# A change to a kernel

A Trainium2 kernel in raw Bass. Each change is traced through the code before it is run; then its result is given, and at the end why.

## The inputs

From the reference program:

~~~python
kernel_name = 'mk_perceiver_d2_seqx_r4_a836a7'
~~~

The reference program's inputs, by name, type and shape:

~~~text
x: float32 [4, 256, 256]
ctx_1024: float32 [4, 4096, 256]
mask_1x1xSxS2_fk1: float32 [1, 1, 256, 4096]
L0_xattn_wq: float32 [256, 256]
L0_xattn_bq: float32 [256]
L0_xattn_wk: float32 [256, 256]
L0_xattn_bk: float32 [256]
L0_xattn_wv: float32 [256, 256]
L0_xattn_bv: float32 [256]
L0_xattn_wo: float32 [256, 256]
L0_xattn_bo: float32 [256]
L0_attn_Wqk: float32 [256, 256]
L0_attn_Wv: float32 [256, 256]
L0_attn_Wo: float32 [256, 256]
L0_attn_tau: float32 [16, 1, 1]
L0_ffn_Wg: float32 [256, 8]
L0_ffn_W_in: float32 [8, 256, 1024]
L0_ffn_W_out: float32 [8, 512, 256]
L1_xattn_Wq: float32 [256, 512]
L1_xattn_Wk: float32 [256, 512]
L1_xattn_Wv: float32 [256, 512]
L1_xattn_Wo: float32 [512, 256]
L1_xattn_bo: float32 [256]
L1_attn_norm_w: float32 [256]
L1_attn_Wq: float32 [256, 256]
L1_attn_Wk: float32 [256, 128]
L1_attn_Wv: float32 [256, 128]
L1_attn_Wo: float32 [256, 256]
L1_attn_gate: float32 []
L1_attn_log_temperature: float32 []
L1_ffn_w1: float32 [1024, 256]
L1_ffn_b1: float32 [1024]
L1_ffn_w2: float32 [256, 1024]
L1_ffn_b2: float32 [256]
~~~

## The kernel

This version passes the check below. Parts that the changes do not touch are left out, as marked.

~~~python
from contextlib import ExitStack, contextmanager
import concourse.bass as bass
from concourse import mybir
F32 = mybir.dt.float32
BF16 = mybir.dt.bfloat16
U32 = mybir.dt.uint32
ALU = mybir.AluOpType
ACT = mybir.ActivationFunctionType
AX = mybir.AxisListType
P = 128
D = 256
KT = D // P
B = 4
S = 256
QT = S // P
N = B * S
NT = N // P
S2 = 4096
CH = 512
TPC = CH // P
PAIRS = S2 // CH // 2
UNITS = 16
NEG = -1.0e30
LOWEST = -3.0e38
MAGIC = 12582912.0
class Ctx:
    def __init__(self, nc):
        self.nc = nc
        self.stack = None
        self.held = []
    def sem(self, name):
        self.held.append(self.stack.enter_context(self.nc.semaphore(name)))
        return self.held[-1]
    @contextmanager
    def stage(self):
        with ExitStack() as self.stack:
            yield
            with self.nc.Block() as block:
                @block.gpsimd
                def _(pool):
                    for held in self.held:
                        pool.sem_clear(held)
            self.held = []
def constants(c, ident, identb, ones, x_in, x_rows, tag):
    nc = c.nc
    cleared, made, copied = c.sem(tag + "cleared"), c.sem(tag + "made"), c.sem(tag + "copied")
    with nc.Block() as block:
        @block.gpsimd
        def _(pool):
            pool.memset(ident[:], 0.0).then_inc(cleared, 1)
            pool.memset(ones[:], 1.0).then_inc(cleared, 1)
            pool.wait_ge(cleared, 2)
            pool.affine_select(out=ident[:], in_=ident[:], compare_op=ALU.not_equal, fill=1.0, base=0,
                               pattern=[[-1, P]], channel_multiplier=1).then_inc(made, 1)
            pool.wait_ge(made, 1)
            pool.tensor_copy(identb[:], ident[:]).then_inc(made, 1)
        @block.sync
        def _(sp):
            sp.dma_start(x_rows.ap(), x_in.rearrange("b s d -> (b s) d")).then_inc(copied, 16)
            sp.wait_ge(copied, 16)
def layer_norm(c, x_rows, xn, xnT, ident, tag):
# ... lines 62 to 64 left out
    with ExitStack() as s:
        x = s.enter_context(nc.sbuf_tensor(tag + "x", [P, NT, D], F32))
        st = s.enter_context(nc.sbuf_tensor(tag + "st", [P, NT, 6], F32))
        mv = s.enter_context(nc.sbuf_tensor(tag + "mv", [P, NT, 2], F32))
        var = s.enter_context(nc.sbuf_tensor(tag + "var", [P, NT], F32))
        std = s.enter_context(nc.sbuf_tensor(tag + "std", [P, NT], F32))
        r = s.enter_context(nc.sbuf_tensor(tag + "r", [P, 5, NT], F32))
        ps = [s.enter_context(nc.psum_tensor(f"{tag}ps{i}", [P, 512], F32)) for i in range(8)]
        block = s.enter_context(nc.Block())
        @block.sync
        def _(sp):
            sp.dma_start(x[:], x_rows.ap().rearrange("(t p) d -> p t d", p=P)).then_inc(x_loaded, 16)
        @block.vector
        def _(dve):
# ... lines 79 to 101 left out
        def _(pe):
            for t in range(NT):
                pe.wait_ge(normed, t + 1)
                for k in range(KT):
                    mm = pe.transpose(ps[t][:, k * P:(k + 1) * P], xn[:, t, k * P:(k + 1) * P], ident[:])
                mm.then_inc(turned, 1)
        @block.scalar
        def _(act):
            act.wait_ge(stats, 2 * NT + 1)
            act.activation(std[:], var[:], ACT.Sqrt).then_inc(root, 1)
            for t in range(NT):
                act.wait_ge(turned, t + 1)
                act.activation(xnT[:, :, t * P:(t + 1) * P],
                               ps[t][:, 0:D].rearrange("p (k n) -> p k n", k=KT), ACT.Copy).then_inc(kept, 1)
            act.wait_ge(kept, NT)
def split_queries(c, xnT, w_q, b_q, scale, HD, qs, tag):
    nc = c.nc
    G = HD // P
    w_loaded, q_ready, q_cut, q_left, q_stored = (c.sem(tag + n) for n in
                                                  ("w_loaded", "q_ready", "q_cut", "q_left", "q_stored"))
    with ExitStack() as s:
        w = s.enter_context(nc.sbuf_tensor(tag + "w", [P, KT, HD], F32))
        bias = s.enter_context(nc.sbuf_tensor(tag + "bias", [P, G], F32))
        q = s.enter_context(nc.sbuf_tensor(tag + "q", [P, G, N], F32))
        rest = s.enter_context(nc.sbuf_tensor(tag + "rest", [P, G, N], F32))
        parts = s.enter_context(nc.sbuf_tensor(tag + "parts", [P, 3, G, N], BF16))
        ps = [s.enter_context(nc.psum_tensor(f"{tag}ps{i}", [P, 512], F32)) for i in range(8)]
# ... lines 129 to 132 left out
        def _(sp):
            sp.dma_start(w[:], w_q.rearrange("(k p) n -> p k n", p=P)).then_inc(w_loaded, 16)
            if b_q is not None:
                sp.dma_start(bias[:], b_q.rearrange("(g p) -> p g", p=P),
                             allow_slow_non_contiguous=True).then_inc(w_loaded, 16)
            for i, part_of in enumerate((1, 3, 4)):
                sp.wait_ge(q_cut, part_of * G)
                sp.dma_start(qs.ap()[i].rearrange("(g p) n -> p g n", p=P), parts[:, i]).then_inc(q_stored, 16)
            sp.wait_ge(q_stored, 48)
        @block.tensor
        def _(pe):
            pe.wait_ge(w_loaded, loads)
            for g in range(G):
                for half in range(halves):
                    for k in range(KT):
                        mm = pe.matmul(ps[(g * halves + half) % 8][:], w[:, k, g * P:(g + 1) * P],
                                       xnT[:, k, half * 512:(half + 1) * 512], start=k == 0, stop=k == KT - 1)
                    mm.then_inc(q_ready, 1)
        @block.scalar
        def _(act):
            act.wait_ge(w_loaded, loads)
            for g in range(G):
                for half in range(halves):
                    act.wait_ge(q_ready, g * halves + half + 1)
                    act.activation(q[:, g, half * 512:(half + 1) * 512], ps[(g * halves + half) % 8][:],
                                   ACT.Identity, bias=bias[:, g:g + 1] if b_q is not None else 0.0).then_inc(q_left, 1)
# ... lines 159 to 174 left out
def scale_mask(c, mask, bias_qk, bias_kq, ident, tag):
    nc = c.nc
    loaded, scaled, turned, kept, stored = (c.sem(tag + n) for n in ("loaded", "scaled", "turned", "kept", "stored"))
    KEYS = S2 // P
    with ExitStack() as s:
        m = s.enter_context(nc.sbuf_tensor(tag + "m", [P, QT, S2], F32))
        mT = s.enter_context(nc.sbuf_tensor(tag + "mT", [P, KEYS, S], F32))
        ps = [s.enter_context(nc.psum_tensor(f"{tag}ps{i}", [P, 512], F32)) for i in range(8)]
        block = s.enter_context(nc.Block())
        @block.sync
        def _(sp):
            for i in range(QT):
                sp.dma_start(m[:, i], mask[0, 0].rearrange("(i p) k -> p i k", p=P)[:, i]).then_inc(loaded, 16)
            sp.wait_ge(scaled, QT)
            sp.dma_start(bias_qk.ap().rearrange("(i p) k -> p i k", p=P), m[:]).then_inc(stored, 16)
            sp.wait_ge(kept, KEYS // 2)
            sp.dma_start(bias_kq.ap().rearrange("(t p) q -> p t q", p=P), mT[:]).then_inc(stored, 16)
            sp.wait_ge(stored, 32)
        @block.vector
        def _(dve):
            dve.wait_ge(loaded, 16 * QT)
            for i in range(QT):
                dve.tensor_scalar(m[:, i], m[:, i], -1.0e9, None, ALU.mult).then_inc(scaled, 1)
        @block.tensor
        def _(pe):
            pe.wait_ge(scaled, QT)
            for t in range(KEYS):
                if t % 2 == 0 and t >= 16:
                    pe.wait_ge(kept, t // 2 - 7)
                for i in range(QT):
                    at = (t % 2) * S + i * P
                    mm = pe.transpose(ps[t // 2 % 8][:, at:at + P], m[:, i, t * P:(t + 1) * P], ident[:])
                mm.then_inc(turned, 1)
        @block.scalar
        def _(act):
            for t in range(0, KEYS, 2):
                act.wait_ge(turned, t + 2)
                act.activation(mT[:, t:t + 2, :], ps[t // 2 % 8][:].rearrange("p (t q) -> p t q", t=2),
                               ACT.Copy).then_inc(kept, 1)
def cross_attention(c, H, ctx, w_k, b_k, w_v, qs, k_rows, v_rows, o_rows, sum_rows, bias_qk, bias_kq, short,
# ... lines 215 to 217 left out
    small = H == 16
    dh = 16 if small else 64
    HD = H * dh
    G = HD // P
    VW = dh + 1 if small else dh
    HV = H * VW
    VU = G
    TPV = TPC // VU
    UM = H * QT
    SETS = H * TPC // 4
    HS = 4 if small else 2
    TS = 4 // HS
    SLOT_K, SLOT_Q = (0, 0, 1, 1, 0, 2), (0, 1, 0, 1, 2, 0)
    KQ = 6 * dh if small else P
    NPARTS = 3 if small else 2
    ND = 6 if small else 4
    NDQ = 6 if small else 8
    NDO = 1 if small else 2
    ONE, M0, S0 = 16, 2 * UM, 2 * SETS
    def sem(n):
        return c.sem(tag + n)
    w_loaded, ones_set, ones_put = sem("w_loaded"), sem("ones_set"), sem("ones_put")
    ctx_in, q_in, max_in, o_out, k_out = sem("ctx_in"), sem("q_in"), sem("max_in"), sem("o_out"), sem("k_out")
    bias_in, keys_in, v_out, v_in, biasT_in = ([sem(f"{n}{u}") for u in range(2)] for n in
                                               ("bias_in", "keys_in", "v_out", "v_in", "biasT_in"))
    ctx_turned, ctxT_kept = sem("ctx_turned"), sem("ctxT_kept")
    k_made, k_kept, k_half, k_rest, k_cut2, k_cut3 = (sem(n) for n in
                                                      ("k_made", "k_kept", "k_half", "k_rest", "k_cut2", "k_cut3"))
    v_made, v_kept = sem("v_made"), sem("v_kept")
    scored, reduced, folded, best_reset = sem("scored"), sem("reduced"), sem("folded"), sem("best_reset")
    negated, max_turned, max_cut = sem("negated"), sem("max_turned"), sem("max_cut")
    out_reset, set_scored, biased, probs, used = (sem(n) for n in ("out_reset", "set_scored", "biased", "probs", "used"))
    summed, sums_made, o_kept = sem("summed"), sem("sums_made"), sem("o_kept")
    LOADS = 32 if b_k is None else 48
    def choose(eng, run):
        if short is None:
            run(0)
        else:
            last_only = eng.value_load(short[0:1, 0:1], min_val=0, max_val=1)
            with eng.If(last_only == 1):
                run(PAIRS - 1)
            with eng.Else():
                run(0)
    settled = {n: sem("settled_" + n) for n in ("sp", "dve", "pe")}
    def settle(eng, n):
        eng.sem_inc(settled[n], 1)
    with ExitStack() as s:
        def sb(n, shape, dt=F32):
            return s.enter_context(nc.sbuf_tensor(tag + n, shape, dt))
        keys = sb("keys", [P, PAIRS, 2 * UNITS, CH], BF16)
        query = sb("query", [P, H if small else 3 * H, S], BF16)
        ctx_sb = sb("ctx_sb", [P, TPC, D])
# ... lines 270 to 272 left out
        v_stage = [sb(f"v_stage{u}", [P, TPV, H, VW]) for u in range(2)]
# ... lines 274 to 288 left out
        bank = [s.enter_context(nc.psum_tensor(f"{tag}bank{i}", [P, 512], F32)) for i in range(4)]
        duo = [s.enter_context(nc.psum_tensor(f"{tag}duo{i}", [P, 1024], F32)) for i in range(2)]
# ... lines 291 to 293 left out
        def _(sp):
# ... lines 295 to 309 left out
            def run(lo):
                PAIRS_RUN = PAIRS - lo
                CHUNKS = 2 * PAIRS_RUN
                with sp.Fori(0, B) as b:
                    sp.wait_ge(o_kept, b + ONE)
                    mine = bass.ds(b * S, S)
                    if small:
                        for i, part in enumerate(SLOT_Q):
                            sp.dma_start(query[i * dh:(i + 1) * dh, :, :],
                                         qs.ap()[part, :, mine].rearrange("(h d) q -> d h q", d=dh)).then_inc(q_in, 16)
                    else:
                        for part in range(2):
                            for row in (0, dh):
                                sp.dma_start(query[row:row + dh, part * H:(part + 1) * H, :],
                                             qs.ap()[part, :, mine].rearrange("(h d) q -> d h q", d=dh)).then_inc(q_in, 16)
                        for odd in range(2):
                            for top, part in ((0, 0 if odd else 2), (dh, 2 if odd else 0)):
                                sp.dma_start(query[top:top + dh, 2 * H + odd:3 * H:2, :],
                                             qs.ap()[part, :, mine].rearrange("(h o d) q -> o d h q", d=dh, o=2)[odd]
                                             ).then_inc(q_in, 16)
                    def load_ctx(p, u):
                        sp.wait_ge(ctx_turned, b * CHUNKS + (p - lo) * 2 + (u + ONE))
                        sp.dma_start(ctx_sb[:], ctx[bass.ds(b, 1), bass.ds(p * 2 * CH + u * CH, CH), :]
                                     .rearrange("b (t k) c -> k (b t) c", k=P)).then_inc(ctx_in, 16)
                    def load_bias(p, u):
                        if masked:
                            sp.wait_ge(reduced, (b * CHUNKS + (p - lo) * 2) * UM + (u * UM - UM + M0))
                            settle(sp, "sp")
                            sp.dma_start(bias[u][:], bias_qk.ap()[:, bass.ds(p * 2 * CH + u * CH, CH)]
                                         .rearrange("(i q) k -> q i k", q=P)).then_inc(bias_in[u], 16)
                    def store_chunk(p, u):
                        n = b * CHUNKS + (p - lo) * 2
                        sp.wait_ge(k_cut2, n * G + (u + 1) * G)
                        sp.wait_ge(k_cut3, n * G + (u + 1) * G)
                        if small:
                            sp.dma_start(k_rows.ap()[u].rearrange("i (g k) n -> k i g n", k=P), kparts[:]).then_inc(k_out, 16)
                            sp.wait_ge(k_out, n * 16 + (u * 16 + 16))
                            for i, part in enumerate(SLOT_K):
                                sp.dma_start(keys[i * dh:(i + 1) * dh, bass.ds(p, 1), u * UNITS:(u + 1) * UNITS, :]
                                             .rearrange("d p h n -> d (p h) n"),
                                             k_rows.ap()[u, part].rearrange("(h d) n -> d h n", d=dh)).then_inc(keys_in[u], 16)
                        else:
                            for part in range(2):
                                for odd in range(2):
                                    to, at = dh * (1 - odd), u * UNITS + 2 * odd + part
                                    sp.dma_start(keys[to:to + dh, bass.ds(p, 1), at:(u + 1) * UNITS:4, :]
                                                 .rearrange("d p h n -> d (p h) n"),
                                                 kparts[dh * odd:dh * odd + dh, part]).then_inc(keys_in[u], 16)
                        for v in range(VU):
                            sp.wait_ge(v_kept, n * VU + (u * VU + v + 1 + ONE))
                            rows = bass.ds(b * S2 + p * 2 * CH + (u * CH + v * TPV * P), TPV * P)
                            sp.dma_start(v_rows.ap()[rows, :].rearrange("(t k) c -> k t c", k=P),
                                         v_stage[v % 2][:].rearrange("p t h w -> p t (h w)")).then_inc(v_out[v % 2], 16)
                    def pair(p, last):
                        load_ctx(p, 1)
                        store_chunk(p, 0)
                        load_bias(p, 1)
                        if not last:
                            load_ctx(p + 1, 0)
                        store_chunk(p, 1)
                        if not last:
                            load_bias(p + 1, 0)
# ... lines 372 to 381 left out
                    for i in range(2):
                        sp.wait_ge(v_out[i], b * (CHUNKS * VU * 8) + (CHUNKS * VU * 8 + ONE))
                    settle(sp, "sp")
                    with sp.Fori(lo, PAIRS) as p:
                        n = b * CHUNKS + (p - lo) * 2
                        for u in range(2):
                            sp.wait_ge(used, n * SETS + (u * SETS - SETS + S0))
                            rows = bass.ds(b * S2 + p * 2 * CH + u * CH, CH)
                            sp.dma_start(value[u][:], v_rows.ap()[rows, :].rearrange("(t k) c -> k t c", k=P)).then_inc(v_in[u], 16)
                            if masked:
                                sp.dma_start(biasT[u][:], bias_kq.ap()[bass.ds(p * 2 * CH + u * CH, CH), :]
                                             .rearrange("(t k) q -> k t q", k=P)).then_inc(biasT_in[u], 16)
                    sp.wait_ge(o_kept, b + 1 + ONE)
                    sp.dma_start(o_rows.ap()[bass.ds(b, 1)].rearrange("b p n -> (b p) n"), slot[0]).then_inc(o_out, 16)
                    if not small:
                        sp.dma_start(sum_rows.ap()[bass.ds(b, 1)].rearrange("b p n -> (b p) n"), slot[1]).then_inc(o_out, 16)
            choose(sp, run)
            sp.wait_ge(o_out, B * NDO * 16)
        @block.gpsimd
        def _(pool):
            if small:
                pool.memset(work[96:128, 0:2048].bitcast(BF16), 1.0).then_inc(ones_set, 1)
                for u in range(2):
                    pool.wait_ge(ones_set, u + 1)
                    pool.memset(v_stage[u][:], 1.0).then_inc(ones_set, 1)
            else:
                pool.memset(onesb[:], 1.0).then_inc(ones_set, 1)
# ... lines 409 to 411 left out
            def run(lo):
                PAIRS_RUN = PAIRS - lo
                CHUNKS = 2 * PAIRS_RUN
                with pool.Fori(0, B) as b:
                    with pool.Fori(lo, PAIRS) as p:
                        for u in range(2):
                            m = (b * CHUNKS + (p - lo) * 2) * G + u * G
                            def third_part(g):
                                pool.wait_ge(k_cut2, m + (g + 1))
                                if not small:
                                    pool.wait_ge(k_rest, m + (g + 2 + ONE if g < G - 1 else G + ONE))
                                pool.tensor_tensor(kparts[:, NPARTS - 1, g], rest[g % 2], kparts[:, NPARTS - 2, g],
                                                   ALU.subtract).then_inc(k_cut3, 1)
                            for g in range(G):
# ... lines 426 to 428 left out
                                else:
# ... lines 430 to 436 left out
                                    pool.tensor_tensor(rest[g % 2][odd], kf[g % 2][odd],
                                                       keys[odd, bass.ds(p, 1), u * UNITS + 4 * g + 2, :].rearrange("d p n -> d (p n)"),
                                                       ALU.subtract).then_inc(k_rest, 1)
                                if g >= 1:
# ... lines 441 to 446 left out
        def _(act):
            act.sem_inc(v_kept, ONE)
            act.sem_inc(o_kept, ONE)
            if not masked:
# ... lines 451 to 455 left out
            def run(lo):
                PAIRS_RUN = PAIRS - lo
                CHUNKS = 2 * PAIRS_RUN
                with act.Fori(0, B) as b:
                    with act.Fori(lo, PAIRS) as p:
                        for u in range(2):
                            n = b * CHUNKS + (p - lo) * 2
                            def second_part(g):
                                act.wait_ge(k_rest, n * G + (u * G + g + 1 + ONE))
                                act.activation(kparts[:, NPARTS - 2, g], rest[g % 2], ACT.Copy).then_inc(k_cut2, 1)
                            act.wait_ge(ctx_turned, n + (u + 1 + ONE))
                            for k in range(KT):
                                ins = act.activation(ctxT[:, k, :], bank[k][:], ACT.Copy)
                            ins.then_inc(ctxT_kept, 1)
                            if u == 1:
                                act.wait_ge(keys_in[0], (b * PAIRS_RUN + (p - lo)) * (ND * 16) + ND * 16)
                            else:
                                act.wait_ge(keys_in[1], (b * PAIRS_RUN + (p - lo)) * (ND * 16) + ONE)
                            for g in range(G):
                                act.wait_ge(k_made, n * G + (u * G + g + 1))
                                act.wait_ge(k_rest, n * G + (u * G + g - 1 + ONE))
                                shifted = bk[:, g:g + 1] if b_k is not None else 0.0
                                act.activation(kf[g % 2], bank[2 + g % 2][:], ACT.Identity, bias=shifted)
                                if small:
                                    act.activation(kparts[:, 0, g], bank[2 + g % 2][:], ACT.Identity,
                                                   bias=shifted).then_inc(k_kept, 1)
                                else:
                                    for odd in range(2):
                                        rows = slice(odd * dh, odd * dh + dh)
                                        for slab in range(2):
                                            at = u * UNITS + 4 * g + 2 * odd + slab
                                            ins = act.activation(keys[rows, bass.ds(p, 1), at, :].rearrange("d p n -> d (p n)"),
                                                                 bank[2 + g % 2][rows, :], ACT.Copy)
                                    ins.then_inc(k_kept, 1)
                                if g >= 1:
                                    second_part(g - 1)
                            second_part(G - 1)
                            for v in range(VU):
                                act.wait_ge(v_made, n * VU + (u * VU + v + 1))
                                act.wait_ge(v_out[v % 2], n * (VU * 8) + ((u * VU // 2 + v // 2) * 16 + ONE))
                                act.activation(v_stage[v % 2][:, :, :, 0:dh],
                                               bank[v % 2][:].rearrange("p (t h w) -> p t h w", t=TPV, h=H),
                                               ACT.Copy).then_inc(v_kept, 1)
                    with act.Fori(lo, PAIRS) as p:
                        for i in range(2 * SETS):
                            m = (b * CHUNKS + (p - lo) * 2) * SETS
                            if masked:
                                act.wait_ge(biased, m + (i + 1 + S0))
                                act.activation(slot[i % 4], slot[i % 4], ACT.Exp).then_inc(probs, 1)
                            else:
                                act.wait_ge(set_scored, m + (i + 1))
                                act.wait_ge(used, m + (i - 3 + S0))
                                act.wait_ge(summed, m * TS + ((i - 3) * TS + S0))
# ... lines 509 to 521 left out
        def _(dve):
# ... lines 523 to 527 left out
            def run(lo):
                PAIRS_RUN = PAIRS - lo
                CHUNKS = 2 * PAIRS_RUN
                with dve.Fori(0, B) as b:
# ... lines 532 to 559 left out
                    dve.tensor_tensor(neg_parts[:, 2, :], neg_rest[:], neg_parts[:, 1, :], ALU.subtract).then_inc(max_cut, 1)
                    dve.wait_ge(v_kept, b * (CHUNKS * VU) + (CHUNKS * VU + ONE))
                    dve.memset(bank[0][:], 0.0)
                    ins = dve.memset(bank[1][:], 0.0)
# ... lines 564 to 591 left out
        def _(pe):
# ... lines 593 to 598 left out
            def run(lo):
                PAIRS_RUN = PAIRS - lo
                CHUNKS = 2 * PAIRS_RUN
                with pe.Fori(0, B) as b:
                    def counted(p):
                        return b * CHUNKS + (p - lo) * 2
                    def turn(p, u):
                        n = counted(p)
                        pe.wait_ge(ctx_in, n * 16 + (u * 16 + 16))
                        pe.wait_ge(v_kept, n * VU + (u * VU + ONE))
                        for k in range(KT):
                            for t in range(TPC):
                                mm = pe.transpose(bank[k][:, t * P:(t + 1) * P], ctx_sb[:, t, k * P:(k + 1) * P], ident[:])
                        mm.then_inc(ctx_turned, 1)
                    def make_keys(p, u, g):
                        n = counted(p)
                        pe.wait_ge(ctxT_kept, n + (u + 1))
                        if g >= 2:
                            pe.wait_ge(k_kept, n * G + (u * G + g - 1))
                        for k in range(KT):
                            mm = pe.matmul(bank[2 + g % 2][:], wk[:, k, g * P:(g + 1) * P], ctxT[:, k, :],
                                           start=k == 0, stop=k == KT - 1)
                        mm.then_inc(k_made, 1)
                    def make_values(p, u, v):
                        n = counted(p)
                        if v >= 2:
                            pe.wait_ge(v_kept, n * VU + (u * VU + v - 1 + ONE))
                        for t in range(TPV):
                            for k in range(KT):
                                at = (v * TPV + t) * P
                                mm = pe.matmul(bank[v % 2][:, t * HD:(t + 1) * HD], ctxT[:, k, at:at + P], wv[:, k, :],
                                               start=k == 0, stop=k == KT - 1)
                        mm.then_inc(v_made, 1)
                    def score(p, u, i):
# ... lines 633 to 638 left out
                        if small:
                            mm = pe.matmul(quad[i % 4], query[0:KQ, h, q],
                                           keys[0:KQ, bass.ds(p, 1), u * UNITS + h, :].rearrange("k p n -> k (p n)"),
                                           start=True, stop=True)
                        else:
                            for x, (tile, slab) in enumerate(((0, 0), (1, 0), (2, 1))):
                                mm = pe.matmul(quad[i % 4], query[:, tile * H + h, q],
                                               keys[:, bass.ds(p, 1), u * UNITS + 2 * h + slab, :].rearrange("k p n -> k (p n)"),
                                               start=x == 0, stop=x == 2)
                        mm.then_inc(scored, 1)
                    STEPS = "tkkvv" if small else "tkkvkvkvv"
                    GAP = 2 if small else 1
                    def make(p, u, x):
                        if x < len(STEPS):
                            g = STEPS[:x].count(STEPS[x])
                            if STEPS[x] == "t":
                                turn(p, u)
                            elif STEPS[x] == "k":
                                make_keys(p, u, g)
                            else:
                                make_values(p, u, g)
                    def score_chunk(p, u, after):
                        for i in range(UM):
                            score(p, u, i)
                            if after is not None and i % GAP == 0:
                                make(*after, i // GAP)
                    for x in range(len(STEPS)):
                        make(lo, 0, x)
                    pe.wait_ge(q_in, b * (NDQ * 16) + NDQ * 16)
# ... lines 668 to 725 left out
def project_heads(c, H, o_rows, sum_rows, b_v, w_o, b_o, x_rows, ones, tag):
    nc = c.nc
    small = H == 16
# ... lines 729 to 732 left out
    W = 4 * S
    with ExitStack() as s:
        def sb(n, shape, dt=F32):
            return s.enter_context(nc.sbuf_tensor(tag + n, shape, dt))
# ... lines 737 to 747 left out
        ps = [s.enter_context(nc.psum_tensor(f"{tag}ps{i}", [P, 512], F32)) for i in range(8)]
        block = s.enter_context(nc.Block())
        NW = 9 if small else 2
        @block.sync
        def _(sp):
            sp.dma_start(o[:], o_rows.ap().rearrange("b p n -> p b n")).then_inc(o_in, 16)
            if not small:
                sp.dma_start(sums[:], sum_rows.ap().rearrange("b p n -> p b n")).then_inc(o_in, 16)
            sp.dma_start(bo[:], b_o.rearrange("(a n) -> a n", a=1)).then_inc(w_in, 16)
            if small:
# ... lines 758 to 764 left out
            else:
                sp.dma_start(wo[:], w_o.rearrange("(g p) n -> p g n", p=P)).then_inc(w_in, 16)
            sp.dma_start(x[:], x_rows.ap().rearrange("(t p) d -> p t d", p=P)).then_inc(x_in, 16)
            sp.wait_ge(added, NT)
            sp.dma_start(x_rows.ap().rearrange("(t p) d -> p t d", p=P), x[:]).then_inc(stored, 16)
            sp.wait_ge(stored, 16)
        @block.gpsimd
        def _(pool):
            if small:
                pool.memset(wo[:], 0.0).then_inc(cleared, 1)
                pool.memset(bv[:], 0.0).then_inc(cleared, 1)
                pool.memset(pick[:], 0.0).then_inc(cleared, 1)
                pool.wait_ge(cleared, 3)
                view = pick[:].rearrange("k (j d) -> k j d", j=4)
                pool.affine_select(out=view, in_=view, compare_op=ALU.not_equal, fill=1.0, base=-16,
                                   pattern=[[-32, 4], [0, 32]], channel_multiplier=1).then_inc(chosen, 1)
# ... lines 781 to 824 left out
def channel_attention(c, xnT, w_qk, w_v, w_o, tau, x_rows, ident, ones, tag):
    nc = c.nc
    DH = 16
    w_in, picks, tau_col = c.sem(tag + "w_in"), c.sem(tag + "picks"), c.sem(tag + "tau_col")
    qk_made, qk_kept, v_made, v_kept = (c.sem(tag + n) for n in ("qk_made", "qk_kept", "v_made", "v_kept"))
    gram_made, step, norms, exped, mixed, mix_kept = (c.sem(tag + n) for n in
                                                     ("gram_made", "step", "norms", "exped", "mixed", "mix_kept"))
    x_in, projected, added, stored = (c.sem(tag + n) for n in ("x_in", "projected", "added", "stored"))
    GB = B * KT
    with ExitStack() as s:
        def sb(n, shape, dt=F32):
            return s.enter_context(nc.sbuf_tensor(tag + n, shape, dt))
# ... lines 837 to 850 left out
        ps = [s.enter_context(nc.psum_tensor(f"{tag}ps{i}", [P, 512], F32)) for i in range(8)]
        block = s.enter_context(nc.Block())
        @block.sync
        def _(sp):
            for w, src in ((wqk, w_qk), (wv, w_v), (wo, w_o)):
                sp.dma_start(w[:], src.rearrange("(k p) n -> p k n", p=P)).then_inc(w_in, 16)
            sp.dma_start(tau_sb[:], tau.rearrange("h a b -> h (a b)")).then_inc(w_in, 16)
            sp.dma_start(x[:], x_rows.ap().rearrange("(t p) d -> p t d", p=P)).then_inc(x_in, 16)
            sp.wait_ge(added, NT)
            sp.dma_start(x_rows.ap().rearrange("(t p) d -> p t d", p=P), x[:]).then_inc(stored, 16)
            sp.wait_ge(stored, 16)
        @block.gpsimd
        def _(pool):
            pool.memset(pick[:], 1.0).then_inc(picks, 1)
            pool.wait_ge(picks, 1)
            pool.affine_select(out=pick[:], in_=pick[:], compare_op=ALU.is_ge, fill=0.0, base=0,
                               pattern=[[1, D]], channel_multiplier=-DH).then_inc(picks, 1)
            pool.wait_ge(picks, 2)
            pool.affine_select(out=pick[:], in_=pick[:], compare_op=ALU.is_ge, fill=0.0, base=DH - 1,
                               pattern=[[-1, D]], channel_multiplier=DH).then_inc(picks, 1)
        @block.tensor
        def _(pe):
# ... lines 873 to 884 left out
            for i in range(KT * 2):
                if i >= 2:
                    pe.wait_ge(v_kept, i - 1)
                for k in range(KT):
                    mm = pe.matmul(ps[4 + i % 2][:], wv[:, k, i // 2 * P:(i // 2 + 1) * P],
# ... lines 890 to 902 left out
            mm.then_inc(norms, 1)
            pe.wait_ge(v_kept, 2 * KT)
            for i in range(GB):
                if i >= 4:
# ... lines 907 to 918 left out
        def _(act):
# ... lines 920 to 922 left out
            for i in range(KT * 2):
                act.wait_ge(v_made, i + 1)
                act.activation(vT[:, i // 2, i % 2 * 512:i % 2 * 512 + 512], ps[4 + i % 2][:], ACT.Copy).then_inc(v_kept, 1)
            act.wait_ge(step, 11)
            for i in range(GB):
# ... lines 928 to 979 left out
def route(c, xnT, w_g, gate, ones, onesb, tag):
    nc = c.nc
    E = 8
    CAP = 320
    w_in, built, logits, step, exped, counted = (c.sem(tag + n) for n in
                                                 ("w_in", "built", "logits", "step", "exped", "counted"))
    with ExitStack() as s:
        def sb(n, shape, dt=F32):
            return s.enter_context(nc.sbuf_tensor(tag + n, shape, dt))
# ... lines 989 to 1000 left out
        ps = [s.enter_context(nc.psum_tensor(f"{tag}ps{i}", [P, 512], F32)) for i in range(2)]
        block = s.enter_context(nc.Block())
        @block.sync
        def _(sp):
            sp.dma_start(wg[:], w_g.rearrange("(k p) n -> p k n", p=P)).then_inc(w_in, 16)
        @block.gpsimd
        def _(pool):
            pool.memset(upto[:], 1.0).then_inc(built, 1)
            pool.memset(onesb[:], 1.0).then_inc(built, 1)
            for e in range(E):
                pool.memset(iota[:, e:e + 1], float(e)).then_inc(built, 1)
            pool.wait_ge(built, 2 + E)
            pool.affine_select(out=upto[:], in_=upto[:], compare_op=ALU.is_ge, fill=0.0, base=0,
                               pattern=[[1, P]], channel_multiplier=-1).then_inc(built, 1)
# ... lines 1015 to 1030 left out
        def _(act):
            act.wait_ge(step, 3)
            act.activation(pr[:], lg[:], ACT.Exp).then_inc(exped, 1)
        @block.vector
        def _(dve):
            def wide(a, n=NT):
                return a.unsqueeze(2).broadcast_to([P, n, E])
# ... lines 1038 to 1092 left out
def experts(c, xnT, gate, w_in_all, w_out_all, x_rows, tag):
    nc = c.nc
    E, F = 8, 512
    FT = F // P
    HALVES = N // 512
    ONE = 16
# ... lines 1099 to 1101 left out
    with ExitStack() as s:
        def sb(n, shape, dt=F32):
            return s.enter_context(nc.sbuf_tensor(tag + n, shape, dt))
# ... lines 1105 to 1109 left out
        ps = [s.enter_context(nc.psum_tensor(f"{tag}ps{i}", [P, 512], F32)) for i in range(8)]
        block = s.enter_context(nc.Block())
        TH = 512 // P
        OUTS = HALVES * TH
        HIDS = HALVES * FT
        @block.sync
        def _(sp):
            sp.dma_start(x[:], x_rows.ap().rearrange("(t p) d -> p t d", p=P)).then_inc(x_in, 16)
            with sp.Fori(0, E // 2) as e:
                for u in range(2):
                    sp.wait_ge(out_made, e * (2 * OUTS) + (u * OUTS - OUTS + 2 * OUTS))
                    sp.dma_start(win[u][:], w_in_all[bass.ds(e * 2 + u, 1)].rearrange("e (k p) n -> p (e k) n", p=P)).then_inc(win_in[u], 16)
                    sp.dma_start(wout[u][:], w_out_all[bass.ds(e * 2 + u, 1)].rearrange("e (k p) n -> p (e k) n", p=P)).then_inc(wout_in[u], 16)
            sp.wait_ge(added, E * OUTS + ONE)
            sp.dma_start(x_rows.ap().rearrange("(t p) d -> p t d", p=P), x[:]).then_inc(stored, 16)
            sp.wait_ge(stored, 16)
        @block.tensor
# ... lines 1127 to 1153 left out
        def _(act):
            with act.Fori(0, E // 2) as e:
                for i in range(2 * HIDS):
                    act.wait_ge(hidden, e * (2 * HIDS) + (i + 1))
                    act.wait_ge(gated, e * (2 * HIDS) + (i - 1 + ONE))
                    act.activation(ga[i % 2][:], ps[2 * (i % 2)][:], ACT.Gelu).then_inc(gelued, 1)
# ... lines 1160 to 1181 left out
def refine_root(dve, step, at, var, root, tmp):
    dve.reciprocal(tmp[:, 0], root).then_inc(step, 1)
    dve.wait_ge(step, at + 1)
    dve.tensor_tensor(tmp[:, 1], tmp[:, 0], tmp[:, 0], ALU.mult).then_inc(step, 1)
    dve.wait_ge(step, at + 2)
    dve.tensor_tensor(tmp[:, 2], tmp[:, 1], var, ALU.mult).then_inc(step, 1)
    dve.wait_ge(step, at + 3)
    dve.tensor_scalar(tmp[:, 1], tmp[:, 2], -0.5, 1.5, ALU.mult, ALU.add).then_inc(step, 1)
    dve.wait_ge(step, at + 4)
    dve.tensor_tensor(tmp[:, 3], tmp[:, 1], tmp[:, 0], ALU.mult).then_inc(step, 1)
def self_attention(c, xn, xnT, norm_w, w_q, w_k, w_v, w_o, gate, log_t, x_rows, ident, ones, tag):
    nc = c.nc
    H, KV, DH = 4, 2, 64
    NQK = (H + KV) * DH
    w_in, x_in, step, rooted, spread, scaled = (c.sem(tag + n) for n in
                                               ("w_in", "x_in", "step", "rooted", "spread", "scaled"))
# ... lines 1198 to 1202 left out
    with ExitStack() as s:
        def sb(n, shape, dt=F32):
            return s.enter_context(nc.sbuf_tensor(tag + n, shape, dt))
# ... lines 1206 to 1222 left out
        duo = [s.enter_context(nc.psum_tensor(f"{tag}duo{i}", [P, 1024], F32)) for i in range(3)]
        mixp = s.enter_context(nc.psum_tensor(tag + "mixp", [P, 512], F32))
        outp = s.enter_context(nc.psum_tensor(tag + "outp", [P, 512], F32))
        block = s.enter_context(nc.Block())
        @block.sync
        def _(sp):
# ... lines 1229 to 1238 left out
            sp.dma_start(two[:, 1:2], log_t).then_inc(w_in, 16)
            sp.dma_start(x[:], x_rows.ap().rearrange("(t p) d -> p t d", p=P)).then_inc(x_in, 16)
            sp.wait_ge(added, NT)
            sp.dma_start(x_rows.ap().rearrange("(t p) d -> p t d", p=P), x[:]).then_inc(stored, 16)
            sp.wait_ge(stored, 16)
        @block.gpsimd
        def _(pool):
            pool.memset(cmask[:], 0.0).then_inc(masks, 1)
            pool.wait_ge(masks, 1)
            for i in range(QT):
                pool.affine_select(out=cmask[:, i, :], in_=cmask[:, i, :], compare_op=ALU.is_ge, fill=NEG, base=i * P,
                                   pattern=[[-1, S]], channel_multiplier=1).then_inc(masks, 1)
# ... lines 1251 to 1412 left out
def feed_forward(c, xn, w1, b1, w2, b2, x_rows, out, identb, ones, tag):
    nc = c.nc
    F = 1024
    FT = F // P
    w_in, x_in, wstep, summed, step, rooted = (c.sem(tag + n) for n in ("w_in", "x_in", "wstep", "summed", "step", "rooted"))
# ... lines 1418 to 1422 left out
    with ExitStack() as s:
        def sb(n, shape, dt=F32):
            return s.enter_context(nc.sbuf_tensor(tag + n, shape, dt))
# ... lines 1426 to 1441 left out
        tp = [s.enter_context(nc.psum_tensor(f"{tag}tp{i}", [P, 1024], BF16)) for i in range(2)]
        up = [s.enter_context(nc.psum_tensor(f"{tag}up{i}", [P, 1024], F32)) for i in range(2)]
        down = [s.enter_context(nc.psum_tensor(f"{tag}down{i}", [P, 512], F32)) for i in range(2)]
        block = s.enter_context(nc.Block())
        @block.sync
        def _(sp):
            sp.dma_start(w1_sb[:], w1.rearrange("(k p) n -> p k n", p=P)).then_inc(w_in, 16)
            sp.dma_start(w2_sb[:], w2.rearrange("(k p) n -> p k n", p=P)).then_inc(w_in, 16)
            sp.dma_start(brow[:, 0:F], b1.rearrange("(a n) -> a n", a=1)).then_inc(w_in, 16)
            sp.dma_start(brow[:, F:], b2.rearrange("(a n) -> a n", a=1)).then_inc(w_in, 16)
            sp.dma_start(x[:], x_rows.ap().rearrange("(t p) d -> p t d", p=P)).then_inc(x_in, 16)
            rows = out.rearrange("b s d -> (b s) d").rearrange("(t p) d -> p t d", p=P)
            for t in range(0, NT, 2):
                sp.wait_ge(added, t + 2)
                sp.dma_start(rows[:, t:t + 2, :], y[:, t:t + 2, :]).then_inc(stored, 16)
            sp.wait_ge(stored, 8 * NT)
        @block.tensor
# ... lines 1459 to 1612 left out
            def add_out(t):
                dve.wait_ge(down_made, t + 1)
                dve.scalar_tensor_tensor(y[:, t, :], down[t % 2][:, 0:D], back2[:, t:t + 1], x[:, t, :],
                                         ALU.mult, ALU.add).then_inc(added, 1)
# ... lines 1617 to 1626 left out
def perceiver(nc, a, out, stages=range(1, 7)):
    with ExitStack() as stack:
        c = Ctx(nc)
        x_rows = nc.dram_tensor("x_rows", [N, D], F32, kind="Internal")
        o_rows = nc.dram_tensor("o_rows", [B, P, 1024], F32, kind="Internal")
        sum_rows = nc.dram_tensor("sum_rows", [B, P, 1024], F32, kind="Internal")
        q0 = nc.dram_tensor("q0", [3, 256, N], BF16, kind="Internal")
        q1 = nc.dram_tensor("q1", [3, 512, N], BF16, kind="Internal")
        k0 = nc.dram_tensor("k0", [2, 3, 256, CH], BF16, kind="Internal")
        v0 = nc.dram_tensor("v0", [B * S2, 16 * 17], F32, kind="Internal")
        v1 = nc.dram_tensor("v1", [B * S2, 8 * 64], F32, kind="Internal")
        bias_qk = nc.dram_tensor("bias_qk", [S, S2], F32, kind="Internal")
        bias_kq = nc.dram_tensor("bias_kq", [S2, S], F32, kind="Internal")
        ident = stack.enter_context(nc.sbuf_tensor("ident", [P, P], F32))
        identb = stack.enter_context(nc.sbuf_tensor("identb", [P, P], BF16))
        ones = stack.enter_context(nc.sbuf_tensor("ones", [P, P], F32))
        with c.stage():
            constants(c, ident, identb, ones, a["x"], x_rows, "c_")
        def normed(s, tag):
            xn = s.enter_context(nc.sbuf_tensor(tag + "xn", [P, NT, D], F32))
            xnT = s.enter_context(nc.sbuf_tensor(tag + "xnT", [P, KT, N], F32))
            layer_norm(c, x_rows, xn, xnT, ident, tag)
            return xn, xnT
# ... lines 1650 to 1664 left out
        if 3 in stages:
            with c.stage(), ExitStack() as s:
                _, xnT = normed(s, "n2_")
                gate = s.enter_context(nc.sbuf_tensor("gate", [P, NT, 8], F32))
                onesb = s.enter_context(nc.sbuf_tensor("onesb", [P, P], BF16))
# ... lines 1670 to 1689 left out
_INS = ["x", "ctx_1024", "mask_1x1xSxS2_fk1", "L0_xattn_wq", "L0_xattn_bq", "L0_xattn_wk", "L0_xattn_bk",
# ... lines 1691 to 1694 left out
def kernel(**inputs):
# ... lines 1696 to 1700 left out
    for name in _INS:
# ... lines 1702 to 1705 left out
        args[name] = nc.dram_tensor(name + "_in", v.shape, mybir.dt.from_np(v.dtype), kind="ExternalInput").ap()
    out = nc.dram_tensor("out", (B, S, D), F32, kind="ExternalOutput").ap()
# ... lines 1708 to 1711 left out
~~~

## The check

Each version is built for the chip and then run in the instruction-level simulator with its race detector on. The run must end, and the outputs must be finite and agree with the reference within bounds. A version can fail by a data race, a semaphore race, a deadlock, NaN or inf, wrong values, a read of memory that it has not written, or a refusal by the build. The simulator fills memory that was never written with NaN and refuses most reads of bytes that still belong to an earlier tile.

## Change 1, to the kernel above

~~~diff
--- before.py
+++ after.py
@@ -229,6 +229,7 @@
     TS = 4 // HS
     SLOT_K, SLOT_Q = (0, 0, 1, 1, 0, 2), (0, 1, 0, 1, 2, 0)
     KQ = 6 * dh if small else P
+    STEPS = "tkkvv" if small else "tkkvkvkvv"
     NPARTS = 3 if small else 2
     ND = 6 if small else 4
     NDQ = 6 if small else 8
@@ -471,7 +472,7 @@
                                 act.wait_ge(keys_in[0], (b * PAIRS_RUN + (p - lo)) * (ND * 16) + ND * 16)
                             else:
                                 act.wait_ge(keys_in[1], (b * PAIRS_RUN + (p - lo)) * (ND * 16) + ONE)
-                            for g in range(G):
+                            def keep_keys(g):
                                 act.wait_ge(k_made, n * G + (u * G + g + 1))
                                 act.wait_ge(k_rest, n * G + (u * G + g - 1 + ONE))
                                 shifted = bk[:, g:g + 1] if b_k is not None else 0.0
@@ -489,13 +490,19 @@
                                     ins.then_inc(k_kept, 1)
                                 if g >= 1:
                                     second_part(g - 1)
-                            second_part(G - 1)
-                            for v in range(VU):
+                            def keep_values(v):
                                 act.wait_ge(v_made, n * VU + (u * VU + v + 1))
                                 act.wait_ge(v_out[v % 2], n * (VU * 8) + ((u * VU // 2 + v // 2) * 16 + ONE))
                                 act.activation(v_stage[v % 2][:, :, :, 0:dh],
                                                bank[v % 2][:].rearrange("p (t h w) -> p t h w", t=TPV, h=H),
                                                ACT.Copy).then_inc(v_kept, 1)
+                            for x, step in enumerate(STEPS):
+                                if step == "k":
+                                    keep_keys(STEPS[:x].count("k"))
+                                elif step == "v":
+                                    keep_values(STEPS[:x].count("v"))
+                                    if x == STEPS.rindex("k") + 1:
+                                        second_part(G - 1)
                     with act.Fori(lo, PAIRS) as p:
                         for i in range(2 * SETS):
                             m = (b * CHUNKS + (p - lo) * 2) * SETS
@@ -646,7 +653,6 @@
                                                keys[:, bass.ds(p, 1), u * UNITS + 2 * h + slab, :].rearrange("k p n -> k (p n)"),
                                                start=x == 0, stop=x == 2)
                         mm.then_inc(scored, 1)
-                    STEPS = "tkkvv" if small else "tkkvkvkvv"
                     GAP = 2 if small else 1
                     def make(p, u, x):
                         if x < len(STEPS):
~~~

### Trace

1. The diff by hunk.
 - Hunk 1 adds `STEPS` beside `KQ` in `cross_attention`. It is a string and touches no memory.
 - Hunk 2 turns ACT's loop over g into `keep_keys(g)`. It touches `kf`, `kparts`, `keys`, `bank[2..3]`, `k_made`, `k_rest` and `k_kept`, and calls `second_part(g - 1)`, which touches `rest`, `kparts` and `k_cut2`.
 - Hunk 3 turns the loop over v into `keep_values(v)`, touching `v_stage`, `bank[0..1]`, `v_made`, `v_out` and `v_kept`. It drives both functions from `STEPS` and moves `second_part(G - 1)` behind the first v after the last k.
 - Hunk 4 drops the old `STEPS` from PE's code.

2. Names. `STEPS` is set in the function body before the engine blocks, and both PE's `make` and ACT's loop read it by closure. PE's `GAP` stays. The values are unchanged, so PE's stream is unchanged. `keep_keys` and `keep_values` close over `n` and `u`, and they are called within the same trip that binds those. The loop variables `x` and `step` shadow nothing that ACT's printed lines use afterwards.

3. Sizes. For H = 16: dh = 16, HD = 256, G = 2, VU = 2, TPV = 2. For the other attention, `q1` has 512 rows and `v1` has 8 * 64 columns, so H = 8, dh = 64, HD = 512, G = 4, VU = 4, TPV = 1.

4. ACT's order, H = 16, "tkkvv". x = 1 gives keep_keys(0). x = 2 gives keep_keys(1) with second_part(0). x = 3 gives keep_values(0), and since `STEPS.rindex("k") + 1` = 3, second_part(1) follows. x = 4 gives keep_values(1). Every g and v is served once.

5. ACT's order, H = 8, "tkkvkvkvv". The positions are t0, k1, k2, v3, k4, v5, k6, v7, v8. The last k is at 6, so the trigger is x = 7. The order is k0, k1 + second_part(0), v0, k2 + second_part(1), v1, k3 + second_part(2), v2, second_part(3), v3. Counts per chunk remain 4 of `k_cut2` and 4 of `v_kept`.

6. Does PE's order fit ACT's new one? For H = 8, PE issues k0 k1 v0 k2 v1 k3 v2 v3. make_keys(2) waits `k_kept` for k0. make_values(2) waits `v_kept` for v0, and make_values(3) for v1. ACT has each of those done earlier in its own order, without anything later from PE. The new order matches PE's production, so `k_made` and `v_made` close no cycle.

7. Is ACT's wait on `v_out` satisfiable at its new places, for H = 16? The line is `act.wait_ge(v_out[v % 2], n * (VU * 8) + ((u * VU // 2 + v // 2) * 16 + ONE))`. With VU = 2, n = 0, u = 0: v = 0 waits 16 and v = 1 waits 16, each on its own semaphore. That is the ONE base, matching SP's end-of-batch wait `CHUNKS * VU * 8 + ONE`. The line which puts the base there is left out; the end-of-batch count fixes it. For u = 1 both wait 32, the first chunk's stores. Those stores need `k_cut2` of the first chunk, which ACT finished in the previous trip. second_part(1) after v0 therefore depends only on older work, so this case proceeds.

8. The same for H = 8, VU = 4, b = 0, p = lo, u = 0, n = 0. v = 0 waits `v_out[0]` >= 0 + (0 + 0) * 16 + 16 = 16, the base. v = 1 waits `v_out[1]` >= 16, the base. v = 2 has v // 2 = 1, so it waits `v_out[0]` >= 32. That needs one real store from `v_stage[0]`, the store of v = 0 of this very chunk, since v2 reuses v0's buffer.

9. Who makes that store? `store_chunk(p, u)` on SP ends with `for v in range(VU)`, issuing the `v_rows` DMA with `.then_inc(v_out[v % 2], 16)`. Before it in the same function stands `sp.wait_ge(k_cut2, n * G + (u + 1) * G)`, which here is 4, then `k_cut3` >= 4. So the store of v = 0 is issued only after all four second parts of this chunk.

10. Has ACT given four by then? Just before v2, ACT has run second_part(0), (1) and (2), so `k_cut2` = 3. second_part(3) is placed after `keep_values(2)`, whose wait is the one in step 8. The only printed increment of `k_cut2` is in `second_part`. Hence ACT waits for `v_out[0]` = 32, SP waits for `k_cut2` = 4, and ACT, whose stream is in order, cannot reach the increment. That is a cycle. Before the change, `second_part(G - 1)` stood ahead of every v, so SP could pass and begin storing v0 while ACT waited for v2.

11. Could another SP path increment `v_out` in time? Printed increments are in `store_chunk` only. A base larger than 16 would break the exactness of SP's wait `b * (CHUNKS * VU * 8) + (CHUNKS * VU * 8 + ONE)`: per batch each semaphore receives CHUNKS * 2 * 16 = CHUNKS * 32 = CHUNKS * VU * 8, and the added ONE is the base. A base of 32 would also have let v2 overwrite `v_stage[0]` before its store. The counts therefore agree with 16.

12. Does it hold in later trips? u = 1: v2 waits 0 + (2 + 1) * 16 + 16 = 64, which is base plus three stores, the third being v0 of chunk u = 1, behind `k_cut2` >= 8 with only 7 given. The same pattern recurs in every chunk, though the first already stops.

13. Is there an earlier fault in the H = 16 attention? The moved second_part(1) reads `rest[1]` and writes `kparts[:, 1, 1]`, still after its `k_rest` wait. GpSimd's third_part waits `k_cut2`. keep_values(0) touches `bank[0]` and `v_stage[0]`, disjoint from those. The ctx turn of the next chunk waits `v_kept` for the whole chunk. `kparts` reuse stays behind `keys_in`, whose waits remain ahead of the loop. Nothing is left unordered by the move.

14. Legality: no new operand, no new semaphore, no space. The instructions are the same ones reordered on ACT. The Trainium skill's page on debugging hangs names unsatisfiable semaphore waits as a cause of a kernel-level hang, which is this shape.

15. Weighing. The H = 16 attention should run through. The H = 8 attention stops in its first chunk on any schedule, since both waits sit in fixed program order on ACT and SP. The call sites are left out, but `q1`, `v1` and the default stages point to that branch being used. The forecast is a deadlock.

Verdict before the run: it deadlocks (chance of passing: 3 in 100).

### Result

The version deadlocked.

~~~text
DeadlockException: Deadlock detected!
simulate(): machine quiescent with 7 timeline(s) still parked — deadlock:
  Core 0: SP waits for ACT, ACT waits for SP.
  The program has branches, so an instruction said to be still to come may never run.
  Core 0: SP is stuck at I-6172 (EventSemaphore, just before kernel.py:356): a1_k_cut2 (Sem100) is 3 and must be >= 4. ACT I-6833 (Activation, kernel.py:466) adds 1 on each pass of its loop, and ACT is stuck in that loop at I-6922; 7 more instructions would add to it.
  Core 0: ACT is stuck at I-6922 (Activation, kernel.py:496): a1_v_out0 (Sem246) is 16 and must be >= 32. SP I-6214 (DMACopy, kernel.py:362) would add 16, but comes 11 instructions after I-6172, where SP is stuck; 7 more instructions would add to it.
  Core 0: DVE is stuck at I-7322 (TensorReduce, kernel.py:555): a1_scored (Sem172) is 0 and must be >= 1. PE I-7798 (Matmult, kernel.py:652) would add 1, but comes 6 instructions after I-11855, where PE is stuck; 63 more instructions would add to it.
  Core 0: PE is stuck at I-11855 (FusedRegOps, just before kernel.py:652): a1_keys_in0 (Sem244) is 0 and must be >= 64. SP I-6181 (DMACopy, kernel.py:356) would add 16, but comes 2 instructions after I-6172, where SP is stuck; 7 more instructions would add to it.
  Core 0: PL is stuck at I-6621 (EventSemaphore, just before kernel.py:424): a1_k_cut2 (Sem100) is 3 and must be >= 4. ACT I-6833 (Activation, kernel.py:466) adds 1 on each pass of its loop, and ACT is stuck in that loop at I-6922; 7 more instructions would add to it.
~~~

## Trying a fix

Steps 8 to 10 found it: ACT waits for `a1_v_out0` 32 at 16, SP for `a1_k_cut2` 4 at 3. A repair must run `second_part(G - 1)` before `keep_values(2)`; swapping those two calls keeps the new interleaving.

~~~diff
--- before.py
+++ after.py
@@ -501,7 +501,7 @@
                                     keep_keys(STEPS[:x].count("k"))
                                 elif step == "v":
-                                    keep_values(STEPS[:x].count("v"))
                                     if x == STEPS.rindex("k") + 1:
                                         second_part(G - 1)
+                                    keep_values(STEPS[:x].count("v"))
                     with act.Fori(lo, PAIRS) as p:
                         for i in range(2 * SETS):
~~~

For H = 8, `k_cut2` reaches 4 before v2 waits, so SP can store v0 and raise `v_out[0]` to 32. The early v0 of a later chunk needs only the preceding chunk's stores, which do not wait on that later chunk. For H = 16 both second parts again precede the values. All counts and memory stay the same. The remaining risk is a hidden ordering in the left-out GpSimd lines, but the key work keeps its old relative order. Chance of passing: 93 in 100.

The patched version passed the check.

The run confirms that the cycle is gone; the patched version was not run on a chip. The patch cures the fault. "A repair must run" is too strong: SP could instead issue the first two value stores ahead of its `k_cut2` wait. For H = 8 the v0 and v1 interleaving stays, but `second_part(3)` no longer runs behind v2; for H = 16 ACT's order is again the one before the change.

## Why change 1 failed

The rule that decides the case comes from the code: each engine's stream is in order, and here each of two streams waits for an increment that stands behind the other's wait. Before the change `second_part(G - 1)` ran ahead of every v, which let SP reach the value stores. A chip would hang as well, since neither wait can be met whatever the timing; the Trainium skill's hang page names unsatisfiable semaphore waits as a cause.

The trace in hindsight. The forecast of a deadlock was right, and steps 8 to 10 decided it. Step 11 inferred the base of `v_out`, whose increment is on left-out lines; the printed 16 settles it. Step 15 took the H = 8 branch from `q1` and `v1` with the call sites left out; the 64 that PE awaits on `a1_keys_in0` equals ND * 16 with ND = 4, which settles that. Step 12's later trips (64 and 8) recount correctly, but the failing version never reached them.

To carry over. When an engine's work is reordered, list for each moved increment the waits that now precede it, and follow each to the other engine's program order: here a double-buffer wait needed a store queued behind a wait for the moved increment.
